# A change to a kernel

A Trainium2 kernel in raw Bass. Each change is traced through the code before it is run; then its result is given, and at the end why.

## The inputs

From the reference program:

~~~python
kernel_name = 'mk_seq_postln_d1_jaxref_r8_ff2d49'
_drawn_inputs = setup_inputs
def setup_inputs(seed: int=0):
    np.random.seed(seed)
    _w = jnp.asarray
    def _L0_attn_setup():
        import jax, jax.numpy as jnp
        import numpy as np
        B, S, D = (2, 256, 256)
        H, G = (16, 4)
        HD = D // H
        KV = HD * G
        key = jax.random.key(seed)
        ks = jax.random.split(key, 5)
        scale = 1.0 / np.sqrt(D)
        return {'x': jax.random.normal(ks[0], (B, S, D), dtype=jnp.float32), 'Wqkv': jax.random.normal(ks[1], (D, D + 2 * KV), dtype=jnp.float32) * scale, 'bqkv': jax.random.normal(ks[2], (D + 2 * KV,), dtype=jnp.float32) * 0.01, 'Wout': jax.random.normal(ks[3], (D, D), dtype=jnp.float32) * scale, 'bout': jax.random.normal(ks[4], (D,), dtype=jnp.float32) * 0.01}
    _L0_attn_in = _L0_attn_setup()
    def _L0_ffn_setup():
        import jax, jax.numpy as jnp
        import numpy as np
        GROUP_SIZE = 64
        def ternary_quant(w_fp32, g=GROUP_SIZE):
            w = w_fp32.astype(jnp.bfloat16)
            w_g = w.reshape(-1, g)
            scale = jnp.clip(jnp.mean(jnp.abs(w_g), axis=-1, keepdims=True), 1e-08, None)
            q = jnp.clip(jnp.round(w_g / scale), -1, 1)
            w_hat = (q * scale).reshape(w.shape)
            return w + jax.lax.stop_gradient(w_hat - w)
        def rms_norm(x):
            eps = jnp.finfo(x.dtype).eps.astype(jnp.float32)
            xf = x.astype(jnp.float32)
            inv = jax.lax.rsqrt(jnp.mean(xf * xf, axis=-1, keepdims=True) + eps)
            return (xf * inv).astype(x.dtype)
        key = jax.random.key(seed)
        k1, k2, k3 = jax.random.split(key, 3)
        B, S, D = (2, 256, 256)
        H = 4 * D
        x = jax.random.normal(k1, (B, S, D), dtype=jnp.float32).astype(jnp.bfloat16)
        w_gate_up = jax.random.normal(k2, (2 * H, D), dtype=jnp.float32) * 0.02
        w_proj = jax.random.normal(k3, (D, H), dtype=jnp.float32) * 0.02
        return {'x': x, 'w_gate_up': w_gate_up, 'w_proj': w_proj}
    _L0_ffn_in = _L0_ffn_setup()
    _d = {'L0_attn_x': _L0_attn_in['x'], 'L0_attn_Wqkv': _L0_attn_in['Wqkv'], 'L0_attn_bqkv': _L0_attn_in['bqkv'], 'L0_attn_Wout': _L0_attn_in['Wout'], 'L0_attn_bout': _L0_attn_in['bout'], 'L0_ffn_w_gate_up': _L0_ffn_in['w_gate_up'], 'L0_ffn_w_proj': _L0_ffn_in['w_proj']}
    _x0 = _d['L0_attn_x']
    _d['L0_attn_x'] = jax.random.normal(jax.random.fold_in(jax.random.key(seed), 1), (16, 256, 256), dtype=_x0.dtype)
    del _x0
    return _d
def setup_inputs(seed=0):
    import zlib
    import numpy as np
    out = dict(_drawn_inputs(seed))
    spreads = {}
    factors = {'L0_attn_bqkv': 5.485, 'L0_attn_bout': 5.462}
    for name, (base, spread) in spreads.items():
        noise = np.random.default_rng([zlib.crc32(name.encode()), seed]).standard_normal(out[name].shape)
        drawn = base * np.exp(spread * noise) if base else spread * noise
        out[name] = jnp.asarray(drawn.astype(out[name].dtype))
    for name, factor in factors.items():
        out[name] = (out[name] * factor).astype(out[name].dtype)
    return out
~~~

## The kernel

This version passes the check below. Parts that the changes do not touch are left out, as marked.

~~~python
from contextlib import ExitStack
import concourse.bass as bass
from concourse import mybir
ALU = mybir.AluOpType
ACT = mybir.ActivationFunctionType
AX = mybir.AxisListType
F32 = mybir.dt.float32
F32R = mybir.dt.float32r
BF16 = mybir.dt.bfloat16
P = 128
B, S, D = 16, 256, 256
H, G, HD = 16, 4, 16
KV = G * HD
F = 4 * D
TT = S // P
DT = D // P
FT = F // P
Q_GROUP = 64
BLOCK = 32
LN_EPS = 1e-5
RMS_EPS = 2.0 ** -23
SLOTS = 8
LOAD_X = 0
X_T = 1
PROJ_Q = 2
PROJ_K = 4
SAVE_Q = 2
STACK_QK = 3
STACK_REST = 8
MAX0 = 9
PROJ_V = 7
SHIFT_T = (13, 17)
EXP0 = 15
PV0 = 16
PV_NORM = (20, 24)
LOAD_RES = 22
ADD_BOUT = 24
PROJ_O = 26
LN1_APPLY = 28
X1_T = 29
FFN0 = 31
DOWN0 = 33
Y_COPY = 40
TWO_BANKS = SLOTS * (B - 1) + EXP0 + SLOTS
SUM_SQ = 40
LN2_STATS = 42
LN2_APPLY = 48
STORE = 50
X_HIGH = 1
Q_COPY = 2
Q_LOW = 2
V_COPY = 7
SHIFT_SPLIT = (13, 17)
O_ADD = 26
# ... lines 55 to 61 left out
MEAN_SQ = 40
INV = 40
RSTD2 = 44
SHORT_ORDER = ("max0", "q", "max1", "sq", "k", "shift0", "o", "shift1", "v", "x", "x1")
SHORT_OFFSET = {"v": PROJ_V, "x": X_T, "q": PROJ_Q, "shift0": SHIFT_T[0], "shift1": SHIFT_T[1],
                "o": PROJ_O, "k": PROJ_K, "x1": X1_T, "sq": SUM_SQ}
SHORT_USES = [(m, name) for m in range(SLOTS) for name in SHORT_ORDER
              if name not in SHORT_OFFSET or SHORT_OFFSET[name] % SLOTS == m]
BANK_TABLE = {0: {"max0": 2, "max1": 1, "sq": 0},
              1: {"max0": 0, "max1": 2, "x": 0, "shift1": 1},
              2: {"max0": 2, "max1": 0, "q": 1, "o": 2},
              3: {"max0": 2, "max1": 1},
              4: {"max0": 0, "max1": 2, "k": 1},
              5: {"max0": 2, "max1": 1, "shift0": 0, "x1": 2},
              6: {"max0": 0, "max1": 1},
              7: {"max0": 0, "max1": 1, "v": 0}}
BANK = {(m, name): BANK_TABLE[m][name] for m, name in SHORT_USES}
W_READ = (1, 2, 3, 5, 8, 10, 12, 14, 16, 18, 20, 22)
W_MAKE = 1
W_TURN = (5, 8, 9, 10, 12, 14, 16, 18, 20, 22, 24, 26)
W_LATER = 9
CLOCK_FROM, CLOCK_TO = 2, 30
W_POOL_FROM = 4
LAST = SLOTS * B + STORE
LATE = SLOTS * (B + 1)
LOOP_FROM, BODY = 64, 2 * SLOTS
LOOPS = (SLOTS * B - LOOP_FROM) // BODY
def first_head(c):
    return 8 * (c // 4) + c % 4
def quadrant(g, i):
    return 2 * (g % 2) + i
class Step:
    def __init__(self, b, s, it):
        self.b, self.s, self.it = b, s, it
        self.par = b % 2
    def count(self, per, extra):
        v = per * self.b + extra
        assert self.it is None or v > 0
        return v if self.it is None else self.it * (2 * per) + v
    def count2(self, per, extra):
        v = per * (self.b // 2) + extra
        assert self.it is None or v > 0
        return v if self.it is None else self.it * per + v
    def seq(self):
        return self.b if self.it is None else self.it * 2 + self.b
class Slot:
    def __init__(self, t, it=None):
        self.t, self.it = t, it
    def once(self, offset):
        if (self.t - offset) % SLOTS:
            return None
        return self.chunk(offset)
    def chunk(self, offset):
        b, s = divmod(self.t - offset, SLOTS)
        if self.it is None and not 0 <= b < B:
            return None
        return Step(b, s, self.it)
def wait(eng, sem, value):
    if isinstance(value, int):
        if value > 0:
            eng.wait_ge(sem, value)
    else:
        eng.wait_ge(sem, value)
def run_slots(eng, slot):
    for t in range(LOOP_FROM):
        slot(Slot(t))
    with eng.Fori(0, LOOPS) as it:
        for t in range(BODY):
            slot(Slot(LOOP_FROM + t, it))
    for t in range(LOOP_FROM + BODY * LOOPS, LAST):
        slot(Slot(t))
def keys(n):
    if n.it is None and n.t == PROJ_Q:
        return Step(0, 0, None)
    st = n.once(PROJ_K)
    return st if st and (st.it is not None or st.b) else None
def late(n):
    return n.it is None and n.t >= LATE
def sums_on_dve(st):
    return st.it is None and st.b == B - 1
def previous_use(slot, position, uses):
    for back in range(slot.t + 1):
        earlier = Slot(slot.t - back, slot.it)
        for use in sorted(uses, key=lambda u: -u[1]):
            st = earlier.once(use[0])
            if st and (back or use[1] < position):
                return st, use
    return None
def postln_layer(nc, x, Wqkv, bqkv, Wout, bout, w_gate_up, w_proj, out):
    ctx = ExitStack()
    with ctx:
        def sb(name, shape, dt=F32):
            return ctx.enter_context(nc.sbuf_tensor(name, shape, dt))
        def ps(name, shape, dt=F32):
            return ctx.enter_context(nc.psum_tensor(name, shape, dt))
        def sem(name):
            return ctx.enter_context(nc.semaphore(name))
        NGU = 2 * F // P
        wgu_raw = sb("wgu_raw", [P, NGU, D])
        wp_raw = sb("wp_raw", [P, DT, F])
        PW = 2 * D
        PG = PW // Q_GROUP
# ... lines 164 to 171 left out
        wpT = sb("wpT", [P, FT, D], F32R)
        wqkv = sb("wqkv", [P, DT, D + 2 * KV])
        wo = sb("wo", [P, DT, D])
        bq = sb("bq", [P, DT])
        bq_s = sb("bq_s", [P, DT])
        bkv = sb("bkv", [2 * KV, 1])
        bo = sb("bo", [P, D])
        ident = sb("ident", [P, P])
        ident_bf = sb("ident_bf", [P, P], BF16)
        ones = sb("ones", [P, 1])
# ... lines 182 to 187 left out
        q_p = sb("q_p", [P, 2, DT, S], F32R)
        kv_f = sb("kv_f", [2 * KV, S])
        k_p = sb("k_p", [KV, 2, S], F32R)
        q_dram = nc.dram_tensor("q_dram", [2, 2, D, S], F32)
        k_dram = nc.dram_tensor("k_dram", [2, 2, KV, S], F32)
        SROWS = 4 * HD
        PAD = SROWS + 1
        XROWS = PAD + 2
        q_st = sb("q_st", [XROWS, 2, H, S], F32R)
        k_st = sb("k_st", [XROWS, 2, G, S], F32R)
        v_ones = sb("v_ones", [P, 2, TT, G, 2 * HD])
        row_max = sb("row_max", [P, 2, H * TT])
        shift_p = [[sb(f"shift{h}_{n}", [H * TT // 2, P], F32R) for n in ("hi", "lo")] for h in range(2)]
        probs = sb("probs", [P, SLOTS, TT, 2, S])
        NB = S // BLOCK
        pvT = sb("pvT", [P, 2 * S])
        den_r = sb("den_r", [P, 2 * NB])
        attB = sb("attB", [P, S])
        attT = sb("attT", [P, DT, S])
        res = sb("res", [P, 2, TT, D])
        r1 = sb("r1", [P, TT, D])
# ... lines 209 to 230 left out
        down_ps = ps("down_ps", [P, TT, D])
        pv_ps = ps("pv_ps", [P, 2, S])
        short_ps = [ps(f"short{i}_ps", [P, TT * S]) for i in range(3)]
        def short(n, name):
            if name == "k" and n.it is None and n.t == PROJ_Q:
                return short_ps[BANK[X_T, "x"]]
            return short_ps[BANK[SHORT_OFFSET.get(name, n.t) % SLOTS, name]]
# ... lines 238 to 240 left out
        q_zeros = [sem(f"q_zeros{i}") for i in range(2)]
        w_act, w_red, w_dve, w_tr, w_ev = sem("w_act"), sem("w_red"), sem("w_dve"), sem("w_tr"), sem("w_ev")
        w_pool = sem("w_pool")
        wo_loaded = sem("wo_loaded")
# ... lines 245 to 248 left out
        q_made, q_read, q_copied, q_lo = sem("q_made"), sem("q_read"), sem("q_copied"), sem("q_lo")
        k_made, k_copied, k_lo = sem("k_made"), sem("k_copied"), sem("k_lo")
        v_made, v_copied = sem("v_made"), sem("v_copied")
        q_saved = [sem(f"q_saved{i}") for i in range(2)]
# ... lines 253 to 260 left out
        pv_done, pv_turned = sem("pv_done"), sem("pv_turned")
        den_done, att_done, att_turned = sem("den_done"), sem("att_done"), sem("att_turned")
        bout_added, o_made = sem("bout_added"), sem("o_made")
        r1_done, bn1_done, var1_done, ve1_done, rstd1_done, x1_done = (
            sem("r1_done"), sem("bn1_done"), sem("var1_done"), sem("ve1_done"), sem("rstd1_done"), sem("x1_done"))
# ... lines 266 to 280 left out
                           wguT[:, :, r * P:(r + 2) * P]))
        for k in range(0, FT, 2):
            pieces.append((wp_raw[:, :, k * P:(k + 2) * P],
                           w_proj.rearrange("(t p) d -> p t d", p=P)[:, :, k * P:(k + 2) * P], [r * 2 * P + a * P for a in range(2) for r in range(DT)],
                           wpT[:, k:k + 2, :]))
        turn_banks = (ffn_ps, down_ps)
        def alternate(n, st):
            return n.it is None and n.t >= TWO_BANKS and st.s % 2 == 1
        def gate_up_bank(n, st, half):
            return exp_ps[:, half, 0:S] if alternate(n, st) else ffn_ps[:, half, :]
        def piece(n, later):
            return W_READ.index(n.t - later) if n.it is None and n.t - later in W_READ else None
        def turned_piece(n, later):
            return W_TURN.index(n.t - later) if n.it is None and n.t - later in W_TURN else None
        def w_dve_count(c):
            return 3 * min(c, W_POOL_FROM) + max(c - W_POOL_FROM, 0)
        def w_pool_count(c):
            return 2 * min(c, W_POOL_FROM) + 4 * max(c - W_POOL_FROM, 0)
        block = ctx.enter_context(nc.Block())
        @block.sync
        def _(sp):
            sp.dma_start(xn[:, 0], x[0].rearrange("(t p) d -> p t d", p=P)).then_inc(x_loaded[0], 16)
            sp.dma_start(xn[:, 1], x[1].rearrange("(t p) d -> p t d", p=P)).then_inc(x_loaded[1], 16)
            for c in range(W_LATER):
                sp.dma_start(pieces[c][0], pieces[c][1]).then_inc(w_loaded[c], 16)
            def sp_wait(semaphore, value):
                wait(sp, semaphore, value)
                if not isinstance(value, int):
                    sp.sem_inc(sp_waited, 1)
            def stack_queries(st, half):
                for c in range(4):
                    sp.dma_start(
                        q_st[c * HD:(c + 1) * HD, st.par, half * H // 2:(half + 1) * H // 2].bitcast(F32),
                        q_dram[st.par, c // 2, half * D // 2:(half + 1) * D // 2].rearrange("(h d) t -> d h t", d=HD)
                    ).then_inc(q_stacked[half][st.par], 16)
            def stack_keys(st):
                sp_wait(k_saved[st.par], st.count2(16, 16))
                for c in range(4):
                    sp.dma_start(
                        k_st[c * HD:(c + 1) * HD, st.par].bitcast(F32),
                        k_dram[st.par, c % 2].rearrange("(g d) t -> d g t", d=HD)).then_inc(k_stacked[st.par], 16)
            def slot(n):
                if st := keys(n):
                    sp_wait(k_lo, st.count(1, 1))
                    sp_wait(k_stacked[st.par], st.count2(64, 0))
                    sp.dma_start(k_dram[st.par].rearrange("a p t -> p a t"), k_p[:].bitcast(F32)
                                 ).then_inc(k_saved[st.par], 16)
                if st := n.once(LOAD_RES):
                    sp_wait(r1_done, st.count(1, -1))
                    sp.dma_start(res[:, st.par], x[st.seq()].rearrange("(t p) d -> p t d", p=P)
                                 ).then_inc(res_loaded[st.par], 16)
                if st := n.once(STACK_QK):
                    sp_wait(q_saved[st.par], st.count2(16, 16))
                    sp_wait(exp_scored, st.count(8, -12))
                    if st.it is None and st.b == 0:
                        stack_keys(st)
                    stack_queries(st, 0)
                    if st.it is None and st.b == 0:
                        stack_queries(st, 1)
                if n.it is None and n.t == STACK_QK + 1:
                    for g in range(G):
                        for i in range(2):
                            at, row = BLOCK * quadrant(g, i) + HD * (g // 2), HD * (g + 4 * i)
                            sp.dma_start(wo[at:at + HD], Wout.rearrange("(h r) n -> r h n", h=2)[row:row + HD]
                                         ).then_inc(wo_loaded, 16)
                    sp.dma_start(bo[:], bout.partition_broadcast(P)).then_inc(wo_loaded, 16)
                    for c in range(W_LATER, len(pieces)):
                        sp.dma_start(pieces[c][0], pieces[c][1]).then_inc(w_loaded[c], 16)
                if st := n.once(SAVE_Q):
                    sp_wait(q_lo, st.count(1, 1))
                    sp_wait(q_stacked[0][st.par], st.count2(64, 0))
                    sp_wait(q_stacked[1][st.par], st.count2(64, 0))
                    sp.dma_start(q_dram[st.par].rearrange("a (m p) t -> p a m t", p=P), q_p[:].bitcast(F32)
                                 ).then_inc(q_saved[st.par], 16)
                if (st := n.once(LOAD_X)) and not (st.it is None and st.b < 2):
                    sp_wait(xT_made, st.count(1, -1))
                    sp.dma_start(xn[:, st.par], x[st.seq()].rearrange("(t p) d -> p t d", p=P)
                                 ).then_inc(x_loaded[st.par], 16)
                if st := n.once(STORE):
                    sp_wait(y_done, st.count(TT, TT))
                    sp.dma_start(out[st.seq()].rearrange("(t p) d -> p t d", p=P), y_out[st.par]
                                 ).then_inc(stored[st.par], 16)
                if (st := n.once(STACK_REST)) and not (st.it is None and st.b == 0):
                    sp_wait(exp_scored, st.count(8, -8))
                    stack_keys(st)
                    stack_queries(st, 1)
                for half in range(2):
                    if st := n.once(SHIFT_T[half]):
                        sp_wait(shift_split, st.count(2, half + 1))
                        for part in range(2):
                            sp.dma_start(
                                q_st[PAD + part:PAD + part + 1, st.par, half * H // 2:(half + 1) * H // 2, :]
                                .bitcast(F32), shift_p[half][part][:].bitcast(F32)).then_inc(shift_loaded[half], 16)
# ... lines 374 to 377 left out
        def _(pe):
            def products(dst, lhs, rhs, start=True, stop=True):
                pairs = list(zip(lhs, rhs))
                for i, (a, b) in enumerate(pairs):
                    last = pe.matmul(dst, a, b, start=start and i == 0, stop=stop and i == len(pairs) - 1)
                return last
            pe.wait_ge(consts_made, 3)
            def turn_weights(c):
                pe.wait_ge(w_pool, w_pool_count(c + 1))
                if c >= 2:
                    pe.wait_ge(w_ev, c - 1)
                flat = w_hat[:, c % 4].rearrange("p g e -> p (g e)")
                for i, at in enumerate(pieces[c][2]):
                    last = pe.transpose(turn_banks[c % 2][:].rearrange("p a b -> p (a b)").bitcast(BF16)[:, i * P:(i + 1) * P],
                                        flat[:, at:at + P], ident_bf[:])
                last.then_inc(w_tr, 1)
            released_by = {"v": (v_copied, 1, 1), "x": (xT_copied, 1, 1), "q": (q_read, 1, 1), "shift0": (shift_split, 2, 1),
                           "shift1": (shift_split, 2, 2),
                           "o": (r1_done, 1, 1), "k": (k_copied, 1, 1), "x1": (x1T_lo, 1, 1),
                           "sq": (ms_done, 1, 1)}
            short_users = [[] for _ in short_ps]
# ... lines 399 to 405 left out
            def use_short(n, name):
                if found := previous_use(n, SHORT_ORDER.index(name), short_users[BANK[n.t % SLOTS, name]]):
                    st, (_, _, released, per, extra) = found
                    wait(pe, released, st.count(per, extra))
                return short(n, name)
            def max_scores(n, st, i):
                if i == 0 and st.s == 0:
                    wait(pe, k_stacked[st.par], st.count2(64, 64))
                if i == 0 and st.s % 4 == 0:
                    wait(pe, q_stacked[st.s // 4][st.par], st.count2(64, 64))
                bank = use_short(n, f"max{i}")
                head = first_head(st.s) + 4 * i
                for t in range(TT):
                    last = pe.matmul(bank[:, t * S:(t + 1) * S], q_st[0:PAD, st.par, head, t * P:(t + 1) * P],
                                     k_st[0:PAD, st.par, st.s % 4, :], start=True, stop=True)
                last.then_inc(max_scored, 1)
            def exp_scores(st):
                wait(pe, shift_loaded[st.s // 4], st.count(32, 32))
                wait(pe, exp_done, st.count(8, st.s))
                for t in range(TT):
                    last = pe.matmul(exp_ps[:, t, :], k_st[:, st.par, st.s % 4, t * P:(t + 1) * P],
                                     q_st[:, st.par, first_head(st.s):first_head(st.s) + 5:4, :], start=True, stop=True)
                last.then_inc(exp_scored, 1)
            def gate_up(n, st):
                wait(pe, x1T_hi, st.count(1, 1))
                if st.it is None and st.b == 0 and st.s == 0:
                    pe.wait_ge(w_ev, len(pieces))
                if alternate(n, st) and n.t - SLOTS < TWO_BANKS and st.s == 1:
                    wait(pe, exp_done, SLOTS * B)
                wait(pe, h_done, st.count(8, st.s - 1 if n.it is None and n.t > TWO_BANKS else st.s))
                for a in range(2):
                    if a:
                        wait(pe, x1T_lo, st.count(1, 1))
                    for half in range(2):
                        c = half * F + st.s * P
                        first = a == 0 and (half == 0 or alternate(n, st))
                        for k in range(DT):
                            last = pe.matmul(gate_up_bank(n, st, half), wguT[:, k, c:c + P], x1T[a][:, st.par, k, :],
                                             start=first and k == 0, stop=a == 1 and k == DT - 1,
                                             skip_group_check=True)
                last.then_inc(ffn_made, 1)
            def down(st):
                wait(pe, h_lo, st.count(8, st.s + 1))
                wait(pe, h_hi, st.count(8, st.s + 1))
                if st.s == 0:
                    wait(pe, y_copied, st.count(1, 0))
                for t in range(TT):
                    for a in range(2):
                        last = pe.matmul(down_ps[:, t, :], h_p[a][:, st.s % 4, t * P:(t + 1) * P], wpT[:, st.s, :],
                                         start=(st.s == 0 and t == 0 and a == 0), stop=(st.s == FT - 1 and a == 1),
                                         skip_group_check=True)
                last.then_inc(down_done, 1)
            def times_v(st):
# ... lines 459 to 470 left out
            def turn(bank, src, done):
                for i, blk in enumerate(src):
                    last = pe.transpose(bank[:, i * P:(i + 1) * P], blk, ident[:])
                last.then_inc(done, 1)
            def turn_maxima(bank, st, half):
                wait(pe, max_taken, st.count(16, 8 * half + 8))
                pe.transpose(bank[0:H * TT // 2, 0:P], row_max[:, st.par, half * H:(half + 1) * H], ident[:]
                             ).then_inc(shift_turned, 1)
            def keep_clock(n, count):
                if n.it is not None or not CLOCK_FROM <= n.t < CLOCK_TO:
                    return
                turned = sum(at < n.t for at in W_TURN)
                if turned:
                    pe.wait_ge(w_ev, turned - 1)
                for _ in range(count):
                    pe.matmul(turn_banks[turned % 2][:, 0, 0:P], ident[:], ident[:], start=True, stop=True)
            def slot(n):
                if st := n.chunk(FFN0):
# ... lines 489 to 510 left out
                if st := n.once(SUM_SQ):
                    bank = use_short(n, "sq")
                    wait(pe, h_summed, st.count(FT - 1, FT - 1))
                    for t in range(TT):
                        last = pe.matmul(bank[:, t:t + 1], sq_sum[:, st.par, t * P:(t + 1) * P], ones[:],
                                         start=True, stop=True)
                    last.then_inc(sq_summed, 1)
                if st := keys(n):
                    bank = use_short(n, "k") if n.t > PROJ_Q else short(n, "k")
                    last = products(bank[:, 0:S], [wqkv[:, k, D:] for k in range(DT)],
# ... lines 521 to 525 left out
                if st := n.once(PROJ_O):
                    bank = use_short(n, "o")
                    wait(pe, att_turned, st.count(2, 2))
                    if st.it is None and st.b == 0:
                        pe.wait_ge(wo_loaded, 16 * (2 * G + 1))
                    for t in range(TT):
                        last = products(bank[:, t * D:(t + 1) * D], [attT[:, m, t * P:(t + 1) * P] for m in range(DT)],
                                        [wo[:, m, :] for m in range(DT)])
                    last.then_inc(o_made, 1)
                if st := n.once(SHIFT_T[1]):
                    bank = use_short(n, "shift1")
                    turn_maxima(bank, st, 1)
                keep_clock(n, 2)
                if st := n.once(PROJ_V):
                    bank = use_short(n, "v")
                    wait(pe, k_copied, st.count(1, 1))
                    turn(bank, [kv_f[:, t * P:(t + 1) * P] for t in range(TT)], v_made)
                keep_clock(n, 2)
                if st := n.chunk(DOWN0):
                    down(st)
                if st := n.once(X_T):
                    bank = use_short(n, "x")
                    wait(pe, x_loaded[st.par], st.count2(16, 16))
                    turn(bank, [xn[:, st.par, t, k * P:(k + 1) * P] for k in range(DT) for t in range(TT)], xT_made)
                if (c := turned_piece(n, 0)) is not None:
                    turn_weights(c)
                if st := n.once(X1_T):
                    bank = use_short(n, "x1")
                    wait(pe, x1_done, st.count(TT, TT))
                    turn(bank, [x1[:, st.par, t, k * P:(k + 1) * P] for k in range(DT) for t in range(TT)], x1_turned)
            run_slots(pe, slot)
        @block.scalar
        def _(act):
            act.dma_start(wqkv[:], Wqkv.rearrange("(t p) n -> p t n", p=P)).then_inc(wqkv_loaded, 16)
            with nc.allow_non_contiguous_dma("bias columns"):
                act.dma_start(bq[:], bqkv[0:D].rearrange("(t p) -> p t", p=P)).then_inc(bias_loaded, 16)
                act.dma_start(bkv[:], bqkv[D:].rearrange("(p o) -> p o", o=1)).then_inc(bias_loaded, 16)
            def read_weights(c):
                raw = pieces[c][0]
                act.wait_ge(w_loaded[c], 16)
                if c >= 2:
                    act.wait_ge(w_pool, w_pool_count(c - 1))
                flat = w_bf[:, c % 2].rearrange("p g e -> p (g e)")
                act.activation(flat.rearrange("p (a b) -> p a b", a=2), raw, ACT.Identity).then_inc(w_act, 1)
                act.wait_ge(w_act, 3 * c + 1)
                act.activation(w_abs[:, c % 2].rearrange("p g e -> p (g e)"), flat, ACT.Abs).then_inc(w_act, 1)
                act.activation(w_sign[:, c % 2].rearrange("p g e -> p (g e)"), flat, ACT.Sign).then_inc(w_act, 1)
            def high(dst, src):
                return act.activation(dst, src, ACT.Identity)
            def both(n, name):
                return short(n, name)[:].rearrange("p (k t) -> p k t", k=2)
            def slot(n):
# ... lines 578 to 582 left out
                if st := n.once(LN2_APPLY):
                    wait(act, shift2_done, st.count(1, 1))
                    wait(act, stored[st.par], st.count2(16, 0))
                    for t in range(TT):
                        act.activation(y_out[st.par][:, t, :], r2[:, t, :], ACT.Identity, bias=shift2[:, t:t + 1],
                                       scale=rstd2[:, t:t + 1]).then_inc(y_done, 1)
                if (c := turned_piece(n, 1)) is not None:
                    act.wait_ge(w_tr, c + 1)
                    high(pieces[c][3], turn_banks[c % 2][:].rearrange("p a b -> p (a b)").bitcast(BF16)[:, 0:4 * P]
                         .rearrange("p (k t) -> p k t", k=2)).then_inc(w_ev, 1)
                if st := n.chunk(EXP0):
                    wait(act, exp_scored, st.count(8, st.s + 1))
# ... lines 595 to 600 left out
                if st := n.once(Q_COPY):
                    if st.it is None and st.b == 0:
                        act.wait_ge(bias_loaded, 16 * 2)
                        act.activation(bq_s[:], bq[:], ACT.Identity, scale=1.0 / HD).then_inc(bq_scaled, 1)
                        act.wait_ge(bq_scaled, 1)
                    wait(act, q_made, st.count(1, 1))
                    wait(act, q_lo, st.count(1, 0))
                    for m in range(DT):
                        last = act.activation(q_f[:, m, :], short(n, "q")[:, m * S:(m + 1) * S], ACT.Identity,
                                              bias=bq_s[:, m:m + 1], scale=1.0 / HD)
                    last.then_inc(q_read, 1)
                    if st.it is not None or st.b > 0:
                        wait(act, q_saved[1 - st.par], Step(st.b - 1, 0, st.it).count2(16, 16))
                    wait(act, q_read, st.count(1, 1))
                    high(q_p[:, 0], q_f[:]).then_inc(q_copied, 1)
                if st := keys(n):
                    wait(act, k_made, st.count(1, 1))
                    wait(act, k_lo, st.count(1, 0))
                    wait(act, v_made, st.count(1, 0))
                    if st.it is not None or st.b > 0:
                        wait(act, k_saved[1 - st.par], Step(st.b - 1, 0, st.it).count2(16, 16))
                    act.activation(kv_f[:], short(n, "k")[:, 0:S], ACT.Identity, bias=bkv[:, 0:1])
                    act.activation(k_p[:, 0, :], short(n, "k")[0:KV, 0:S], ACT.Identity, bias=bkv[0:KV, 0:1]
                                   ).then_inc(k_copied, 1)
                if st := n.chunk(H_HIGH0):
                    wait(act, h_done, st.count(8, st.s + 1))
# ... lines 627 to 634 left out
                    act.activation(dst, h_f[:, st.s % 2, :], ACT.Square).then_inc(h_squared, 1)
                if (c := piece(n, 0)) is not None:
                    read_weights(c)
                if st := n.once(X1_HIGH):
# ... lines 639 to 653 left out
        def _(dve):
            dve.memset(k_st[SROWS:XROWS].bitcast(F32), 1.0).then_inc(k_ones, 1)
            dve.memset(q_st[SROWS:PAD, 0].bitcast(F32), 0.0).then_inc(q_zeros[0], 1)
            def low(dst, src, hi):
                return dve.tensor_tensor(dst, src, hi.bitcast(F32), ALU.subtract)
            def both(n, name):
                return short(n, name)[:].rearrange("p (k t) -> p k t", k=2)
            def take_maximum(n, st, i):
                wait(dve, max_scored, st.count(16, 2 * st.s + i + 1))
                if st.s == 0 and i == 0:
                    wait(dve, shift_turned, st.count(2, -2))
                head = first_head(st.s) + 4 * i
                dve.tensor_reduce(row_max[:, st.par, head * TT:(head + 1) * TT], short(n, f"max{i}")[:].rearrange("p (t k) -> p t k", t=TT), AX.X, ALU.max
                                  ).then_inc(max_taken, 1)
            def shift_rows(n, st, half):
                src = short(n, f"shift{half}")[0:H * TT // 2, 0:P]
                hi, lo = shift_p[half]
                wait(dve, shift_turned, st.count(2, half + 1))
                wait(dve, shift_loaded[half], st.count(32, 0))
                dve.tensor_scalar(hi[:], src, -1.0, None, ALU.mult).then_inc(shift_hi, 1)
                wait(dve, shift_hi, st.count(2, half + 1))
                dve.scalar_tensor_tensor(lo[:], src, -1.0, hi[:].bitcast(F32), ALU.mult, ALU.subtract
                                         ).then_inc(shift_split, 1)
            def x1_low(n, st):
                wait(dve, x1T_hi, st.count(1, 1))
                low(x1T[1][:, st.par], both(n, "x1"), x1T[0][:, st.par]).then_inc(x1T_lo, 1)
            def tern_weights(c):
                dve.wait_ge(w_act, 3 * c + 3)
                dve.tensor_reduce(w_sum[:], w_abs[:, c % 2], AX.X, ALU.add).then_inc(w_red, 1)
                dve.wait_ge(w_red, 3 * c + 1)
                dve.tensor_scalar(w_scale[:, c % 2], w_sum[:], 1.0 / Q_GROUP, 1e-8, ALU.mult, ALU.max).then_inc(w_red, 1)
                dve.wait_ge(w_red, 3 * c + 2)
                dve.tensor_scalar(w_half[:], w_scale[:, c % 2], 0.5, None, ALU.mult).then_inc(w_red, 1)
                dve.wait_ge(w_red, 3 * c + 3)
                if c >= 4:
                    dve.wait_ge(w_tr, c - 3)
                half = w_half[:].unsqueeze(2).broadcast_to([P, PG, Q_GROUP])
                scale = w_scale[:, c % 2].unsqueeze(2).broadcast_to([P, PG, Q_GROUP])
                hat = w_hat[:, c % 4]
                dve.tensor_tensor(hat, w_abs[:, c % 2], half, ALU.is_gt).then_inc(w_dve, 1)
                if c < W_POOL_FROM:
                    dve.wait_ge(w_dve, 3 * c + 1)
                    dve.tensor_tensor(hat, hat, scale, ALU.mult).then_inc(w_dve, 1)
                    dve.wait_ge(w_dve, 3 * c + 2)
                    dve.tensor_tensor(hat, hat, w_sign[:, c % 2], ALU.mult).then_inc(w_dve, 1)
            def slot(n):
                if st := n.chunk(MAX0):
                    take_maximum(n, st, 0)
                if st := n.once(LN2_STATS):
# ... lines 703 to 705 left out
                    for t in range(TT):
                        dve.scalar_tensor_tensor(r2[:, t, :], y_sb[:, t, :], inv[:, t:t + 1], x1[:, st.par, t, :],
                                                 ALU.mult, ALU.add).then_inc(r2_done, 1)
                    for t in range(TT):
                        wait(dve, r2_done, st.count(TT, t + 1))
# ... lines 711 to 717 left out
                if st := n.chunk(GATE0):
                    wait(dve, tanh_done, st.count(8, st.s + 1))
                    dve.scalar_tensor_tensor(gated[:, st.s % 2, :], tanh[:, st.s % 2, :], 1.0, gate_up_bank(n, st, 1),
                                             ALU.add, ALU.mult).then_inc(gated_done, 1)
                if st := n.chunk(H0):
                    wait(dve, gated_done, st.count(8, st.s + 1))
                    wait(dve, h_lo, st.count(8, st.s - 1))
                    wait(dve, h_squared, st.count(8, st.s - 1))
                    dve.tensor_tensor(h_f[:, st.s % 2, :], gated[:, st.s % 2, :], gate_up_bank(n, st, 0), ALU.mult
                                      ).then_inc(h_done, 1)
                if st := n.once(SHIFT_SPLIT[0]):
                    shift_rows(n, st, 0)
                if (st := n.chunk(H_LOW0)) and st.s and sums_on_dve(st):
                    wait(dve, h_squared, st.count(8, st.s + 1))
                    wait(dve, h_summed, st.count(FT - 1, st.s - 1))
                    dve.tensor_tensor(sq_sum[:, st.par, :], sq_sum[:, st.par, :], h_sq[:, st.s % 2, :], ALU.add
                                      ).then_inc(h_summed, 1)
                if (st := n.once(X1_LOW)) and not late(n):
                    x1_low(n, st)
                if st := n.chunk(MAX0):
                    take_maximum(n, st, 1)
                if (c := piece(n, W_MAKE)) is not None:
                    tern_weights(c)
                if st := n.once(SHIFT_SPLIT[1]):
                    shift_rows(n, st, 1)
                if st := n.once(MEAN_SQ):
                    wait(dve, sq_summed, st.count(1, 1))
                    dve.tensor_scalar(ms[:], short(n, "sq")[:, 0:TT], 1.0 / F, 4.0 * RMS_EPS, ALU.mult, ALU.add
                                      ).then_inc(ms_done, 1)
                for half in range(2):
                    if st := n.once(PV_NORM[half]):
                        wait(dve, pv_done, st.count(2, half + 1))
                        wait(dve, att_done, st.count(2, half))
                        dve.transpose(pvT[:], pv_ps[:].rearrange("p g t -> p (g t)")).then_inc(pv_turned, 1)
                        wait(dve, pv_turned, st.count(2, half + 1))
                        dve.reciprocal(den_r[:], pvT[:].rearrange("p (n e) -> p n e", e=BLOCK)[:, :, HD]
                                       ).then_inc(den_done, 1)
                        wait(dve, den_done, st.count(2, half + 1))
                        wait(dve, att_turned, st.count(2, half))
                        dve.tensor_tensor(
                            attB[:].rearrange("p (b g d) -> p g b d", b=NB, g=2),
                            pvT[:].rearrange("p (g b e) -> p g b e", g=2, b=NB)[:, :, :, 0:HD],
                            den_r[:].rearrange("p (g b) -> p g b", g=2).unsqueeze(3).broadcast_to([P, 2, NB, HD]),
                            ALU.mult).then_inc(att_done, 1)
                        wait(dve, att_done, st.count(2, half + 1))
                        wait(dve, o_made, st.count(1, 0))
                        dve.transpose(attT[:, half, :], attB[:]).then_inc(att_turned, 1)
                if st := keys(n):
                    wait(dve, k_copied, st.count(1, 1))
                    low(k_p[:, 1, :], kv_f[0:KV, :], k_p[:, 0, :]).then_inc(k_lo, 1)
                if st := n.once(V_COPY):
                    wait(dve, v_made, st.count(1, 1))
                    wait(dve, pv_done, st.count(2, -2))
                    v = short(n, "v")[:, 0:TT * P].rearrange("p (t r g d) -> p t r g d", t=TT, r=2, g=G)
                    for t in range(TT):
                        last = dve.tensor_copy(v_ones[:, st.par, t, :, 0:HD], v[:, t, 1])
                    last.then_inc(v_copied, 1)
                if st := n.once(O_ADD):
                    wait(dve, o_made, st.count(1, 1))
                    wait(dve, bout_added, st.count(1, 1))
                    wait(dve, x1_done, st.count(TT, 0))
                    dve.tensor_tensor(r1[:], both(n, "o"), res[:, st.par], ALU.add).then_inc(r1_done, 1)
                    wait(dve, r1_done, st.count(1, 1))
                    for t in range(TT):
                        dve.bn_stats(st1[:, t, :], r1[:, t, :]).then_inc(bn1_done, 1)
                    wait(dve, bn1_done, st.count(TT, TT))
# ... lines 784 to 788 left out
        def _(pool):
            pool.memset(ident[:], 0.0).then_inc(consts_made, 1)
            pool.memset(ones[:], 1.0)
            pool.memset(minus_half[:], -0.5)
            pool.memset(minus_one[:], -1.0)
            pool.memset(ln_eps[:], LN_EPS)
            pool.memset(v_ones[:], 1.0)
            pool.wait_ge(consts_made, 1)
            pool.affine_select(out=ident[:], in_=ident[:], compare_op=ALU.not_equal, fill=1.0, base=0,
                               pattern=[[-1, P]], channel_multiplier=1).then_inc(consts_made, 1)
            pool.wait_ge(consts_made, 2)
            pool.tensor_copy(ident_bf[:], ident[:]).then_inc(consts_made, 1)
            pool.wait_ge(consts_made, 3)
            pool.memset(q_st[SROWS:PAD, 1].bitcast(F32), 0.0).then_inc(q_zeros[1], 1)
            pool.wait_ge(q_zeros[1], 1)
            def rsqrt(dst, src, done):
                pool.tensor_tensor(dst, src, minus_half[:], ALU.pow).then_inc(done, 1)
            def slot(n):
                if st := n.chunk(H_LOW0):
                    wait(pool, h_hi, st.count(8, st.s + 1))
                    wait(pool, down_done, st.count(8, st.s - 3))
                    pool.tensor_tensor(h_p[1][:, st.s % 4, :], h_f[:, st.s % 2, :],
                                       h_p[0][:, st.s % 4, :].bitcast(F32), ALU.subtract).then_inc(h_lo, 1)
                    if st.s and not sums_on_dve(st):
                        wait(pool, h_squared, st.count(8, st.s + 1))
                        wait(pool, h_summed, st.count(FT - 1, st.s - 1))
                        pool.tensor_tensor(sq_sum[:, st.par, :], sq_sum[:, st.par, :], h_sq[:, st.s % 2, :], ALU.add
                                           ).then_inc(h_summed, 1)
                if st := n.once(RSTD1):
                    wait(pool, var1_done, st.count(TT, TT))
                    pool.tensor_tensor(ve1[:], mv1[:, :, 1], ln_eps[:], ALU.add).then_inc(ve1_done, 1)
                    wait(pool, ve1_done, st.count(1, 1))
                    rsqrt(rstd1[:], ve1[:], rstd1_done)
                    wait(pool, rstd1_done, st.count(1, 1))
                    pool.tensor_tensor(mean1[:], mv1[:, :, 0], minus_one[:], ALU.mult).then_inc(mean1_done, 1)
                    wait(pool, mean1_done, st.count(1, 1))
                    pool.tensor_tensor(shift1[:], mean1[:], rstd1[:], ALU.mult).then_inc(shift1_done, 1)
                if st := n.once(INV):
                    wait(pool, ms_done, st.count(1, 1))
                    rsqrt(inv[:], ms[:], inv_done)
                if st := n.once(Q_LOW):
                    wait(pool, q_copied, st.count(1, 1))
                    pool.tensor_tensor(q_p[:, 1], q_f[:], q_p[:, 0].bitcast(F32), ALU.subtract).then_inc(q_lo, 1)
                if (c := piece(n, W_MAKE)) is not None:
                    pool.wait_ge(w_dve, w_dve_count(c + 1))
                    hat = w_hat[:, c % 4]
                    if c >= W_POOL_FROM:
                        scale = w_scale[:, c % 2].unsqueeze(2).broadcast_to([P, PG, Q_GROUP])
                        pool.tensor_tensor(hat, hat, scale, ALU.mult).then_inc(w_pool, 1)
                        pool.wait_ge(w_pool, w_pool_count(c) + 1)
                        pool.tensor_tensor(hat, hat, w_sign[:, c % 2], ALU.mult).then_inc(w_pool, 1)
                        pool.wait_ge(w_pool, w_pool_count(c) + 2)
                    pool.tensor_tensor(hat, hat, w_bf[:, c % 2], ALU.subtract).then_inc(w_pool, 1)
                    pool.wait_ge(w_pool, w_pool_count(c + 1) - 1)
                    pool.tensor_tensor(hat, hat, w_bf[:, c % 2], ALU.add).then_inc(w_pool, 1)
                if st := n.once(RSTD2):
                    wait(pool, var2_done, st.count(TT, TT))
                    pool.tensor_tensor(ve2[:], mv2[:, :, 1], ln_eps[:], ALU.add).then_inc(ve2_done, 1)
                    wait(pool, ve2_done, st.count(1, 1))
                    rsqrt(rstd2[:], ve2[:], rstd2_done)
                    wait(pool, rstd2_done, st.count(1, 1))
                    pool.tensor_tensor(mean2[:], mv2[:, :, 0], minus_one[:], ALU.mult).then_inc(mean2_done, 1)
                    wait(pool, mean2_done, st.count(1, 1))
                    pool.tensor_tensor(shift2[:], mean2[:], rstd2[:], ALU.mult).then_inc(shift2_done, 1)
                if st := n.once(ADD_BOUT):
                    if st.it is None and st.b == 0:
                        pool.wait_ge(wo_loaded, 16 * (2 * G + 1))
                    wait(pool, res_loaded[st.par], st.count2(16, 16))
                    for t in range(TT):
                        last = pool.tensor_tensor(res[:, st.par, t, :], res[:, st.par, t, :], bo[:], ALU.add)
                    last.then_inc(bout_added, 1)
            run_slots(pool, slot)
_INS = ["L0_attn_x", "L0_attn_Wqkv", "L0_attn_bqkv", "L0_attn_Wout", "L0_attn_bout", "L0_ffn_w_gate_up",
        "L0_ffn_w_proj"]
def kernel(**inputs):
# ... lines 864 to 869 left out
    for name in _INS:
        a = _np.ascontiguousarray(inputs[name])
        arrays[f"in_{name}_dram"] = a
        args.append(nc.dram_tensor(f"in_{name}_dram", a.shape, _mybir.dt.from_np(a.dtype), kind="ExternalInput").ap())
    out = nc.dram_tensor("out_0_dram", (B, S, D), _mybir.dt.float32, kind="ExternalOutput").ap()
# ... lines 875 to 878 left out
~~~

## The check

Each version is built for the chip and then run in the instruction-level simulator with its race detector on. The run must end, and the outputs must be finite and agree with the reference within bounds. A version can fail by a data race, a semaphore race, a deadlock, NaN or inf, wrong values, a read of memory that it has not written, or a refusal by the build. The simulator fills memory that was never written with NaN and refuses most reads of bytes that still belong to an earlier tile. The race detector takes semaphore waits and drains, with what follows from them, as order. Queue order serves between TensorE's matmuls and transposes, except in the row-tile case below; on another engine it does not order a compute instruction's write after an earlier compute instruction's read, whatever the distance. It also counts as data races, when nothing orders them, two engines on one PSUM bank and 32-partition quadrant, reads included; two matmuls from different row tiles of one tiling mode into one bank and quadrant; and two Pool instructions in which different Q7 cores both read or both write the same 16 partitions, the cores being counted from each operand's start partition. A wait on an engine's compute instruction covers its earlier compute instructions. Most reads of SBUF or PSUM bytes last written under another tensor's name are refused, padding included.

## Change 1, to the kernel above

~~~diff
--- before.py
+++ after.py
@@ -33,6 +33,7 @@
 EXP0 = 15
 PV0 = 16
 PV_NORM = (20, 24)
+PV_BACK = (21, 25)
 LOAD_RES = 22
 ADD_BOUT = 24
 PROJ_O = 26
@@ -81,6 +82,7 @@
 W_TURN = (5, 8, 9, 10, 12, 14, 16, 18, 20, 22, 24, 26)
 W_LATER = 9
 CLOCK_FROM, CLOCK_TO = 2, 30
+CLOCK_WAIT, CLOCK_LONG = 8, 18
 W_POOL_FROM = 4
 LAST = SLOTS * B + STORE
 LATE = SLOTS * (B + 1)
@@ -139,6 +141,10 @@
     return n.it is None and n.t >= LATE
 def sums_on_dve(st):
     return st.it is None and st.b == B - 1
+def product_on_pool(st):
+    return st.it is not None or 2 <= st.b < B - 1
+def low_keys_on_pool(st):
+    return st.it is not None or st.b >= 3
 def previous_use(slot, position, uses):
     for back in range(slot.t + 1):
         earlier = Slot(slot.t - back, slot.it)
@@ -296,6 +302,12 @@
             return 3 * min(c, W_POOL_FROM) + max(c - W_POOL_FROM, 0)
         def w_pool_count(c):
             return 2 * min(c, W_POOL_FROM) + 4 * max(c - W_POOL_FROM, 0)
+        def normalised(eng):
+            return eng.tensor_tensor(
+                attB[:].rearrange("p (b g d) -> p g b d", b=NB, g=2),
+                pvT[:].rearrange("p (g b e) -> p g b e", g=2, b=NB)[:, :, :, 0:HD],
+                den_r[:].rearrange("p (g b) -> p g b", g=2).unsqueeze(3).broadcast_to([P, 2, NB, HD]),
+                ALU.mult).then_inc(att_done, 1)
         block = ctx.enter_context(nc.Block())
         @block.sync
         def _(sp):
@@ -549,6 +561,8 @@
                     turn(bank, [xn[:, st.par, t, k * P:(k + 1) * P] for k in range(DT) for t in range(TT)], xT_made)
                 if (c := turned_piece(n, 0)) is not None:
                     turn_weights(c)
+                if n.it is None and n.t == CLOCK_WAIT:
+                    keep_clock(n, CLOCK_LONG)
                 if st := n.once(X1_T):
                     bank = use_short(n, "x1")
                     wait(pe, x1_done, st.count(TT, TT))
@@ -677,6 +691,10 @@
             def x1_low(n, st):
                 wait(dve, x1T_hi, st.count(1, 1))
                 low(x1T[1][:, st.par], both(n, "x1"), x1T[0][:, st.par]).then_inc(x1T_lo, 1)
+            def turn_attention(st, half):
+                wait(dve, att_done, st.count(2, half + 1))
+                wait(dve, o_made, st.count(1, 0))
+                dve.transpose(attT[:, half, :], attB[:]).then_inc(att_turned, 1)
             def tern_weights(c):
                 dve.wait_ge(w_act, 3 * c + 3)
                 dve.tensor_reduce(w_sum[:], w_abs[:, c % 2], AX.X, ALU.add).then_inc(w_red, 1)
@@ -752,17 +770,14 @@
                         wait(dve, pv_turned, st.count(2, half + 1))
                         dve.reciprocal(den_r[:], pvT[:].rearrange("p (n e) -> p n e", e=BLOCK)[:, :, HD]
                                        ).then_inc(den_done, 1)
-                        wait(dve, den_done, st.count(2, half + 1))
-                        wait(dve, att_turned, st.count(2, half))
-                        dve.tensor_tensor(
-                            attB[:].rearrange("p (b g d) -> p g b d", b=NB, g=2),
-                            pvT[:].rearrange("p (g b e) -> p g b e", g=2, b=NB)[:, :, :, 0:HD],
-                            den_r[:].rearrange("p (g b) -> p g b", g=2).unsqueeze(3).broadcast_to([P, 2, NB, HD]),
-                            ALU.mult).then_inc(att_done, 1)
-                        wait(dve, att_done, st.count(2, half + 1))
-                        wait(dve, o_made, st.count(1, 0))
-                        dve.transpose(attT[:, half, :], attB[:]).then_inc(att_turned, 1)
-                if st := keys(n):
+                        if not product_on_pool(st):
+                            wait(dve, den_done, st.count(2, half + 1))
+                            wait(dve, att_turned, st.count(2, half))
+                            normalised(dve)
+                            turn_attention(st, half)
+                    if (st := n.once(PV_BACK[half])) and product_on_pool(st):
+                        turn_attention(st, half)
+                if (st := keys(n)) and not low_keys_on_pool(st):
                     wait(dve, k_copied, st.count(1, 1))
                     low(k_p[:, 1, :], kv_f[0:KV, :], k_p[:, 0, :]).then_inc(k_lo, 1)
                 if st := n.once(V_COPY):
@@ -804,6 +819,11 @@
             def rsqrt(dst, src, done):
                 pool.tensor_tensor(dst, src, minus_half[:], ALU.pow).then_inc(done, 1)
             def slot(n):
+                for half in range(2):
+                    if (st := n.once(PV_BACK[half])) and product_on_pool(st):
+                        wait(pool, den_done, st.count(2, half + 1))
+                        wait(pool, att_turned, st.count(2, half))
+                        normalised(pool)
                 if st := n.chunk(H_LOW0):
                     wait(pool, h_hi, st.count(8, st.s + 1))
                     wait(pool, down_done, st.count(8, st.s - 3))
@@ -829,6 +849,10 @@
                 if st := n.once(Q_LOW):
                     wait(pool, q_copied, st.count(1, 1))
                     pool.tensor_tensor(q_p[:, 1], q_f[:], q_p[:, 0].bitcast(F32), ALU.subtract).then_inc(q_lo, 1)
+                if (st := keys(n)) and low_keys_on_pool(st):
+                    wait(pool, k_copied, st.count(1, 1))
+                    pool.tensor_tensor(k_p[:, 1, :], kv_f[0:KV, :], k_p[:, 0, :].bitcast(F32), ALU.subtract
+                                       ).then_inc(k_lo, 1)
                 if (c := piece(n, W_MAKE)) is not None:
                     pool.wait_ge(w_dve, w_dve_count(c + 1))
                     hat = w_hat[:, c % 4]
~~~

### Trace

1. The diff in order.
 - `PV_BACK = (21, 25)`, `CLOCK_WAIT, CLOCK_LONG = 8, 18`: new slot offsets and a matmul count.
 - `product_on_pool`, `low_keys_on_pool`: choose samples 2..14 and 3..15; both are true for every looped slot.
 - `normalised(eng)`: writes attB from pvT and den_r, increments att_done.
 - PE slot: after `turn_weights(c)`, at t = 8, `keep_clock(n, 18)` writes `turn_banks[...][:, 0, 0:P]` (ffn_ps or down_ps).
 - DVE: `turn_attention` holds the att_done and o_made waits and the transpose into attT. PV_NORM keeps the product only when it is not on Pool. PV_BACK turns attB for Pool samples. The low half of the keys leaves DVE from b = 3.
 - Pool: PV_BACK product at the top of the slot; low half of the keys after Q_LOW (kv_f, k_p, k_lo).

2. Which samples go where. Half 0 of b = 2 has PV_NORM at t = 36 and PV_BACK at t = 37, static. At t = 64, `(64-24)/8 = 5`: half 1 of b = 5 is reciprocated inside the loop, and its PV_BACK is t = 65, also inside, where both engines see `st.it is not None`. At the far end, b = 13 half 1 has PV_NORM at t = 128 and PV_BACK at 129, static with `2 <= 13 < 15`. b = 14 has PV_BACK at 133 and 137. b = 15 stays on DVE. Each half is produced exactly once, so att_done and att_turned keep two counts per sample.

3. Can DVE overwrite pvT or den_r while Pool reads them? PV_NORM still starts with `wait(dve, att_done, st.count(2, half))`. For b = 3, half 0 that is att_done >= 6, which Pool's product for b = 2, half 1 raises. The transpose into pvT and the later reciprocal into den_r both follow this wait. Pool's own read is behind `wait(pool, den_done, st.count(2, half + 1))`, and the reciprocal followed a wait on pv_turned, so pvT is covered as well.

4. attB reuse: Pool waits att_turned >= 2b + half before writing. For b = 2, half 0 that is 4, so DVE's last transpose and its own earlier products are complete. At b = 15 DVE writes attB after it has itself waited for att_done >= 30. attT is guarded by `wait(dve, o_made, st.count(1, 0))` as before, and PROJ_O still needs att_turned 2b + 2, raised at slot 25, one slot ahead of 26.

5. Two incrementers on att_done: DVE gives counts 1 to 4, Pool 5 to 30, DVE 31 and 32. Pool's fifth is behind den_done >= 5, which DVE raises after its fourth is waited on; DVE's 31st is behind att_done >= 30. The increments are ordered, so no wait can be met by a different set.

6. Could the two engines block each other? Pool at t = 37 needs den_done from DVE's t = 36; half 1 at t = 41 needs att_turned from DVE's t = 37. DVE at t = 37 needs att_done from the very top of Pool's t = 37. In the printed lines, each of these edges points to the same or an earlier slot, and Pool's wait never needs DVE's current slot. Some offsets (H0, H_LOW0, RSTD1) are left out; no cycle appears in what is printed.

7. Keys on Pool. For b = 3 (t = 28), Pool waits k_copied >= 4. ACT raised it after `k_lo >= 3` and after k_saved of sample 2, so the DMA that read k_p is finished and DVE's third k_lo increment precedes Pool's first. ACT's next write of kv_f waits k_lo >= 4. The kv_f write precedes the incrementing activation on ACT, so one wait covers both inputs.

8. Legality of the Pool operands: attB, pvT, den_r, kv_f and k_p are all SBUF, which meets the rule on the Trainium skill's PSUM page that GpSimd cannot touch PSUM. All start at partition 0, so each Q7 core keeps the same 16 partitions from one instruction to the next. The subtract has the form of the existing Q_LOW line.

9. The clock hunk. At t = 8, `turned_piece(n, 0)` returns `W_TURN.index(8) = 1`, so `turn_weights(1)` runs first. It writes transposes into `turn_banks[1 % 2]`, which is down_ps, as bf16 columns 0 to 511, and the last one raises w_tr to 2. Then `n.t == CLOCK_WAIT` calls `keep_clock(n, 18)`; 8 lies within 2..30.

10. Which bank does that call take? `turned = sum(at < n.t for at in W_TURN)` counts only 5, because 8 < 8 is false: turned = 1. The bank is `turn_banks[1 % 2]`, again down_ps. The wait is `pe.wait_ge(w_ev, turned - 1)`, that is w_ev >= 0, which holds at once. The two existing calls in the slot stand before `turn_weights`, where turned = 1 names the bank not yet filled; the new call stands after it, where the same number names the bank just filled.

11. Does anything order the new matmuls against ACT's reading? ACT at t = 9 does `act.wait_ge(w_tr, c + 1)` with c = 1, then reads `turn_banks[1]` as bf16 columns 0 to 511 into `pieces[1][3]` and raises w_ev to 2. The increment on w_tr sits on the last transpose, ahead of the 18 matmuls, so ACT's wait does not cover them. PE waits for no w_ev above 0 before them. PE's next such wait, w_ev >= 1 at t = 9, comes after them and concerns piece 0.

12. The bytes overlap: each matmul writes fp32 columns 0 to 127 of down_ps, the same bytes as bf16 columns 0 to 255, the first two of the four transposes. down_ps is 2 x 256 x 4 = 2048 bytes per partition, one bank. The PSUM page of the Trainium skill states that a TensorE write and a ScalarE read on one bank and quadrant at once are a collision, which the hardware does not arbitrate. Queue order on PE settles the transposes against the matmuls, but only in the harmful direction: the transposed weights are replaced by identity values.

13. Forecast. The attention and key moves are closed by the att_done, att_turned and k_lo waits. The 18 matmuls at t = 8 write the bank that ACT is about to empty, with no semaphore between them on any schedule. The corrupted half of weight piece 1 would also give wrong values, but the unordered PE write against the ACT read is met first, so a data race on down_ps is expected.

Verdict before the run: it fails with a data race (chance of passing: 4 in 100).

### Result

The version failed with a data race.

~~~text
PsumBankConflict: PSUM bank conflict (core 0): Activation READ(down_ps) and the earlier PE WRITE(down_ps) both use PSUM bank 3, partitions 0-31, and nothing orders them: the earlier instruction is PE instruction #66 and engine Activation is only synchronized with PE instructions through #48.
Prior Instruction I-602 :  PE Matmult out=[dt.float32@down_ps_set:[[512, 128], [1, 128]]] in=[dt.float32@ident_set:[[128, 128], [1, 128]], dt.float32@ident_set:[[128, 128], [1, 128]]] start_tensor_calc=True stop_tensor_calc=True tile_size=(128, 128) tile_position=(0, 0) 
Current Instruction I-3999 : ACT Activation wait:S[w_tr]>=2 out=[dt.float32r@wguT_set+256:[[4096, 128], [2048, 2], [1, 256]]] in=[dt.bfloat16@down_ps_set:[[1024, 128], [1, 512]], 0, 1, 0] func=ActivationFunctionType.Identity  update:S[w_ev]++1
~~~

## Trying a fix

Steps 10 and 11 found it: PE #66, a `keep_clock(n, CLOCK_LONG)` matmul, writes down_ps (bank 3), while the ACT read's `w_tr` >= 2 covers PE only through #48. The repair must put the long run before the increment; moving it above `turn_weights(c)` keeps its slot and length.

~~~diff
--- before.py
+++ after.py
@@ -560,8 +560,8 @@
                     wait(pe, x_loaded[st.par], st.count2(16, 16))
                     turn(bank, [xn[:, st.par, t, k * P:(k + 1) * P] for k in range(DT) for t in range(TT)], xT_made)
+                if n.it is None and n.t == CLOCK_WAIT:
+                    keep_clock(n, CLOCK_LONG)
                 if (c := turned_piece(n, 0)) is not None:
                     turn_weights(c)
-                if n.it is None and n.t == CLOCK_WAIT:
-                    keep_clock(n, CLOCK_LONG)
                 if st := n.once(X1_T):
                     bank = use_short(n, "x1")
~~~

At t = 8 the 18 matmuls now precede the transposes of piece 1 in PE's queue. The transposes overwrite the identity values, and the wait on `w_tr` >= 2 covers both before ACT reads. No earlier piece used down_ps, so `w_ev` >= 0 suffices, and no semaphore count changes. The remaining risk is a second fault in the Pool products or keys that this early race hid; their printed waits and counts close. Chance of passing: 92 in 100.

The patched version passed the check.

The pass confirms that the long run before `turn_weights(c)` orders those writes; the attention and key moves passed with it, untested alone and not run on a chip. The patch cures the fault and gives up only the place after the transposes. "The repair must put the long run before the increment" is too strong: counting the piece just turned would name `ffn_ps`, behind `w_ev >= 1`, in the old place.

## Why change 1 failed

The deciding rule is in the message and on the Trainium skill's PSUM page: a TensorE write and a ScalarE access on one bank and quadrant must be ordered. Before the change, both `keep_clock` calls stood before `turn_weights` in the slot, so their count named the bank not filled last, and `w_ev >= turned - 1` covered any earlier piece in it. By that page, accesses that overlap in time raise `PSUM_COLLISION`, and colliding reads mostly get wrong data. Nothing keeps these two apart, so a chip can be harmed; the version was not run there.

The trace in hindsight. Steps 9 to 11 decided it, and they hold. The recount agrees: 48 + 18 = 66.

The second effect, wrong values from the overwritten half, depends on when ACT reads, and the message does not report it. The passing run also supports steps 2 to 8, since it keeps the attention and key moves unchanged. Step 6 left open the offsets that are left out, and step 9's four transposes rest on ACT's `0:4 * P`, since part of the list of pieces is not printed.

To carry over. When a call that picks a double-buffered PSUM bank from a count is added after the producer in the same slot, recompute the count there. If the new writes can still reach a bank that the consumer reads, check that the consumer's wait covers them, or that they wait until the consumer has finished.
